# FFN phase of a fused cross-attention and LoRA-MoE kernel: start-up semaphore credits, zeroing of the LoRA-down accumulator, and waits ahead of the down-projection adds

A Trainium2 kernel in raw Bass, reviewed for correctness before it was run.

## The reference

~~~python
import numpy as np
import jax
import jax.numpy as jnp
def _softmax(x, axis=-1):
    return jax.nn.softmax(x, axis=axis)
def _gelu(x):
    return jax.nn.gelu(x, approximate=True)
def _silu(x):
    return jax.nn.silu(x)
def _sigmoid(x):
    return jax.nn.sigmoid(x)
def _layernorm(x, axis=-1, eps=1e-05):
    m = jnp.mean(x, axis=axis, keepdims=True)
    v = jnp.var(x, axis=axis, keepdims=True)
    return (x - m) / jnp.sqrt(v + eps)
def _scatter_add(tgt, idx, src, axis=0):
    return tgt.at[idx].add(src)
def _segment_sum(src, seg, n):
    return jax.ops.segment_sum(src, seg, n)
kernel_name = 'mk_xattn_ffn_d1_seqx_r4_c2f571'
def setup_inputs(seed: int=0):
    np.random.seed(seed)
    _w = jnp.asarray
    def _rec_inputs():
        import jax
        import jax.numpy as jnp
        _rk = jax.random.key(seed)
        x = -0.000125 + 0.9999 * jax.random.normal(jax.random.fold_in(_rk, 1), (8, 512, 512), jnp.float32)
        _lenS = 512 - jax.random.randint(jax.random.fold_in(_rk, 7), (8,), 0, max(1, 512 // 4) + 1, jnp.int32)
        _lenS2 = 64 - jax.random.randint(jax.random.fold_in(_rk, 8), (8,), 0, max(1, 64 // 4) + 1, jnp.int32)
        _ctx_2048P = jax.random.normal(jax.random.fold_in(_rk, 11), (8, 16, 512), jnp.float32)
        _ctx_2048c = jax.random.dirichlet(jax.random.fold_in(_rk, 511), 0.3 * jnp.ones((16,), jnp.float32), (8, 64))
        _ctx_2048t = jnp.einsum('bsk,bkd->bsd', _ctx_2048c, _ctx_2048P)
        _ctx_2048t = _ctx_2048t * jax.lax.rsqrt(jnp.mean(jnp.square(_ctx_2048t)) + 1e-12) * 0.953939
        ctx_2048 = 0.00222621 + 0.99962 * (_ctx_2048t + 0.3 * jax.random.normal(jax.random.fold_in(_rk, 611), (8, 64, 512), jnp.float32))
        itok_Sx4_0_63 = jax.random.randint(jax.random.fold_in(_rk, 12), (512, 4), 0, 64, jnp.int32)
        return (x, ctx_2048, itok_Sx4_0_63)
    x, ctx_2048, itok_Sx4_0_63 = _rec_inputs()
    def _L0_xattn_setup():
        import math
        import jax, jax.numpy as jnp
        import numpy as np
        B, S, D, N, K, TOPK = (4, 1024, 512, 64, 4, 2)
        key = jax.random.key(seed)
        k0, k1, k2, k3, k4 = jax.random.split(key, 5)
        token_states = jax.random.normal(k0, (B, S, D), dtype=jnp.float32)
        set_states = jax.random.normal(k1, (B, N, D), dtype=jnp.float32)
        desc_router = jax.random.normal(k2, (N, D), dtype=jnp.float32)
        token_to_sets = jax.random.randint(k3, (S, K), 0, N)
        bound = 1.0 / math.sqrt(D)
        W_q = jax.random.uniform(k4, (D, D), jnp.float32, -bound, bound)
        b_q = jnp.zeros((D,), jnp.float32)
        return {'token_states': token_states, 'set_states': set_states, 'desc_router': desc_router, 'W_q': W_q, 'b_q': b_q, 'token_to_sets': token_to_sets}
    _L0_xattn_all = _L0_xattn_setup()
    _L0_xattn_in = {k: v for k, v in _L0_xattn_all.items() if k in ('desc_router', 'W_q', 'b_q')}
    del _L0_xattn_all
    def _L0_ffn_setup():
        import jax, jax.numpy as jnp
        import numpy as np
        B, S, H, F, E, R, K = (2, 256, 512, 1792, 8, 32, 2)
        def _gather_slot(a_all, e):
            return jnp.take_along_axis(a_all, e[:, None, None], axis=1)[:, 0]
        key = jax.random.key(seed)
        ks = jax.random.split(key, 12)
        sc = 0.02
        n = lambda k, shape, s: jax.random.normal(k, shape, dtype=jnp.float32) * s
        return {'hidden_states': n(ks[0], (B, S, H), 1.0), 'Wg': n(ks[1], (E, H), sc), 'W1': n(ks[2], (F, H), sc), 'W2': n(ks[3], (H, F), sc), 'W3': n(ks[4], (F, H), sc), 'A1': n(ks[5], (E, R, H), sc), 'B1': n(ks[6], (E, F, R), sc), 'A2': n(ks[7], (E, R, F), sc), 'B2': n(ks[8], (E, H, R), sc), 'A3': n(ks[9], (E, R, H), sc), 'B3': n(ks[10], (E, F, R), sc)}
    _L0_ffn_all = _L0_ffn_setup()
    _L0_ffn_in = {k: v for k, v in _L0_ffn_all.items() if k in ('Wg', 'W1', 'W2', 'W3', 'A1', 'B1', 'A2', 'B2', 'A3', 'B3')}
    del _L0_ffn_all
    return {'x': x, 'ctx_2048': ctx_2048, 'itok_Sx4_0_63': itok_Sx4_0_63, 'L0_xattn_desc_router': _L0_xattn_in['desc_router'], 'L0_xattn_W_q': _L0_xattn_in['W_q'], 'L0_xattn_b_q': _L0_xattn_in['b_q'], 'L0_ffn_Wg': _L0_ffn_in['Wg'], 'L0_ffn_W1': _L0_ffn_in['W1'], 'L0_ffn_W2': _L0_ffn_in['W2'], 'L0_ffn_W3': _L0_ffn_in['W3'], 'L0_ffn_A1': _L0_ffn_in['A1'], 'L0_ffn_B1': _L0_ffn_in['B1'], 'L0_ffn_A2': _L0_ffn_in['A2'], 'L0_ffn_B2': _L0_ffn_in['B2'], 'L0_ffn_A3': _L0_ffn_in['A3'], 'L0_ffn_B3': _L0_ffn_in['B3']}
def reference(x, ctx_2048, itok_Sx4_0_63, L0_xattn_desc_router, L0_xattn_W_q, L0_xattn_b_q, L0_ffn_Wg, L0_ffn_W1, L0_ffn_W2, L0_ffn_W3, L0_ffn_A1, L0_ffn_B1, L0_ffn_A2, L0_ffn_B2, L0_ffn_A3, L0_ffn_B3):
    import jax
    import jax.numpy as jnp
    def _L0_xattn_ref(token_states, set_states, desc_router, W_q, b_q, token_to_sets):
        import math
        import jax, jax.numpy as jnp
        import numpy as np
        B, S, D, N, K, TOPK = (4, 1024, 512, 64, 4, 2)
        batch, seq_len, d = token_states.shape
        num_sets = set_states.shape[1]
        scale = 1.0 / math.sqrt(d)
        q = jnp.einsum('bsd,ed->bse', token_states, W_q) + b_q
        scores = jnp.einsum('bse,ne->bsn', q, desc_router) * scale
        valid = token_to_sets >= 0
        mask = ((token_to_sets[:, :, None] == jnp.arange(num_sets)[None, None, :]) & valid[:, :, None]).any(axis=1)
        neg_inf = jnp.array(-jnp.inf, scores.dtype)
        scores = jnp.where(mask[None, :, :], scores, neg_inf)
        topk_vals, topk_idx = jax.lax.top_k(scores, TOPK)
        b_i = jnp.arange(batch)[:, None, None]
        s_i = jnp.arange(seq_len)[None, :, None]
        scores = jnp.full_like(scores, neg_inf).at[b_i, s_i, topk_idx].set(topk_vals)
        weights = jax.nn.softmax(scores, axis=-1)
        return jnp.einsum('bsn,bnd->bsd', weights, set_states)
    def _L0_ffn_ref(hidden_states, Wg, W1, W2, W3, A1, B1, A2, B2, A3, B3):
        import jax, jax.numpy as jnp
        import numpy as np
        B, S, H, F, E, R, K = (2, 256, 512, 1792, 8, 32, 2)
        def _gather_slot(a_all, e):
            return jnp.take_along_axis(a_all, e[:, None, None], axis=1)[:, 0]
        b, s, h = hidden_states.shape
        x = hidden_states.reshape(-1, h)
        nE = Wg.shape[0]
        logits = x @ Wg.T
        probs = jax.nn.softmax(logits.astype(jnp.float32), axis=-1)
        rw, sel = jax.lax.top_k(probs, K)
        rw = (rw / rw.sum(axis=-1, keepdims=True)).astype(x.dtype)
        base1 = x @ W1.T
        base3 = x @ W3.T
        a1_all = jnp.einsum('th,erh->ter', x, A1)
        a3_all = jnp.einsum('th,erh->ter', x, A3)
        out = jnp.zeros_like(x)
        for k in range(K):
            e = sel[:, k]
            mask = jax.nn.one_hot(e, nE, dtype=x.dtype)
            a1 = _gather_slot(a1_all, e)
            a3 = _gather_slot(a3_all, e)
            lora1 = jnp.einsum('ter,efr->tf', mask[:, :, None] * a1[:, None, :], B1)
            lora3 = jnp.einsum('ter,efr->tf', mask[:, :, None] * a3[:, None, :], B3)
            x1 = base1 + lora1
            x3 = base3 + lora3
            x2 = jax.nn.silu(x1) * x3
            down = x2 @ W2.T
            a2_all = jnp.einsum('tf,erf->ter', x2, A2)
            a2 = _gather_slot(a2_all, e)
            lora2 = jnp.einsum('ter,ehr->th', mask[:, :, None] * a2[:, None, :], B2)
            out = out + (down + lora2) * rw[:, k:k + 1]
        return out.reshape(b, s, h)
    x = x + _L0_xattn_ref(_layernorm(x, axis=-1), ctx_2048, L0_xattn_desc_router, L0_xattn_W_q, L0_xattn_b_q, itok_Sx4_0_63)
    x = x + _L0_ffn_ref(_layernorm(x, axis=-1), L0_ffn_Wg, L0_ffn_W1, L0_ffn_W2, L0_ffn_W3, L0_ffn_A1, L0_ffn_B1, L0_ffn_A2, L0_ffn_B2, L0_ffn_A3, L0_ffn_B3)
    return x
_drawn_inputs = setup_inputs
def setup_inputs(seed=0):
    import zlib
    import numpy as np
    out = dict(_drawn_inputs(seed))
    spreads = {'L0_xattn_b_q': (0.0, 0.1)}
    factors = {'L0_ffn_Wg': 6.432,
     'L0_ffn_A1': 8.0,
     'L0_ffn_B1': 8.0,
     'L0_ffn_A2': 8.0,
     'L0_ffn_B2': 8.0,
     'L0_ffn_A3': 8.0,
     'L0_ffn_B3': 8.0}
    for name, (base, spread) in spreads.items():
        noise = np.random.default_rng([zlib.crc32(name.encode()), seed]).standard_normal(out[name].shape)
        drawn = base * np.exp(spread * noise) if base else spread * noise
        out[name] = jnp.asarray(drawn.astype(out[name].dtype))
    for name, factor in factors.items():
        out[name] = (out[name] * factor).astype(out[name].dtype)
    return out
~~~

## The kernel before

This version failed with a data race:

~~~text
RaceCondition: Single-core race (core 0)
WRITE(credit) without proper synchronization with prior op WRITE(credit) which is DVE instruction #665, but this WRITE is only synchronized with DVE instructions through #664.
Prior Instruction I-3428 : DVE Memset out=[dt.float32@credit_set:[[1, 128], [1, 1]]] mode=Const constant=0  update:S[dp_free]+=4
Current Instruction I-3429 : DVE Memset out=[dt.float32@credit_set:[[1, 128], [1, 1]]] mode=Const constant=0  update:S[silu1]+=2
~~~

Parts that the change does not touch are left out, as marked.

~~~python
import concourse.bass as bass
from concourse import mybir
from contextlib import ExitStack
P = 128
B, S, H, F = 8, 512, 512, 1792
N, TOK = 64, 4
E, R = 8, 32
ER = E * R
KC = H // P
TT = S // P
FC = F // P
AC = ER // P
GROUPS = FC // 2
UPC = 2 * KC * P + 2 * AC * P
DNC = H + ER
WCOLS = UPC + DNC
LORA = 2 * KC * P
SELR = 32
EPS = 1e-5
FAR = 3.0e38
SCALE = float(H) ** -0.5
f32 = mybir.dt.float32
# ... lines 23 to 25 left out
ALU = mybir.AluOpType
ACT = mybir.ActivationFunctionType
def build_front(nc, io, scratch, keep):
    w_scr, x1_scr, xt_scr, sel_scr = scratch
    A13h, A13l, B2h, B2l = keep
    with ExitStack() as ctx:
        def sb(name, shape, dt=f32):
            return ctx.enter_context(nc.sbuf_tensor(name, shape, dt))
        def sem(name):
            return ctx.enter_context(nc.semaphore(name))
# ... lines 36 to 83 left out
        pt = [ctx.enter_context(nc.psum_tensor(f"pt{i}", [P, 512], f32)) for i in range(5)]
        pm = ctx.enter_context(nc.psum_tensor("pm", [P, 512], f32))
        pc = [ctx.enter_context(nc.psum_tensor(f"pc{i}", [P, 512], f32)) for i in range(2)]
# ... lines 87 to 104 left out
        xn_done = sem("xn_done")
        xt_ready = sem("xt_ready")
        xt_done = sem("xt_done")
        sc_ready = sem("sc_ready")
# ... lines 109 to 119 left out
        NAT = [("W1", 0, H), ("W3", H, H), ("B1", 2 * H, ER), ("B3", 2 * H + ER, ER),
# ... lines 121 to 200 left out
        def _(pe):
# ... lines 202 to 254 left out
            def transposes(stage, b):
                for i in range(TT):
# ... lines 257 to 259 left out
                    for k in range(KC):
                        mm = pe.transpose(pt[i][:, k * P:(k + 1) * P], xn[:, i, k * P:(k + 1) * P], ident[:, :])
                    mm.then_inc(xt_ready, 1)
            def front(b):
                transposes(0, b)
# ... lines 265 to 303 left out
        def _(act):
            for bank in range(6):
                act.wait_ge(small_t, bank + 1)
                if bank < 4:
                    dst = A13h[:, bank // 2, 2 * (bank % 2):2 * (bank % 2) + 2, :].rearrange("p k c -> p (k c)")
                else:
                    dst = B2h[:, bank - 4, :]
                act.activation(dst, pt[bank % 4][:, :], ACT.Copy).then_inc(small_hi, 1)
            for c in range(FC):
                i, j = c // 2, c % 2
                if i >= 1:
                    act.wait_ge(ws_out[j], 16 * i)
                for t in (0, 2, 4):
                    act.wait_ge(wt_ready, 5 * c + t + 1)
                    lo, hi = 512 * t, min(512 * (t + 1), WCOLS)
                    act.activation(w_t[j][:, lo:hi], pt[t][:, 0:hi - lo], ACT.Copy).then_inc(wt_act, 1)
            def root(n):
                act.wait_ge(ve_done, n)
                act.activation(sd[:, :], ve[:, :], ACT.Sqrt).then_inc(sd_done, 1)
            def take(stage, b):
                dst = xt2 if stage else xt
                if stage and b >= 1:
                    act.wait_ge(xt_out, 16 * b)
                for i in range(TT):
                    act.wait_ge(xt_ready, 2 * TT * b + stage * TT + i + 1)
                    act.activation(dst[:, :, i * P:(i + 1) * P], pt[i][:, :].rearrange("p (k t) -> p k t", k=KC),
                                   ACT.Copy).then_inc(xt_done, 1)
            def expo(n, scale):
                act.wait_ge(gap_done, n)
                act.activation(eg[:, :], gap[:, :], ACT.Exp, scale=scale).then_inc(eg_done, 1)
            for b in range(B):
                root(2 * b + 1)
                take(0, b)
                expo(2 * b + 1, SCALE)
                act.wait_ge(wdt_ready, 2 * b + 1)
                act.activation(wd_t[:, :], pt[4][0:N, :], ACT.Copy).then_inc(wdt_done, 1)
                root(2 * b + 2)
                take(1, b)
                expo(2 * b + 2, 1.0)
                act.wait_ge(wdt_ready, 2 * b + 2)
                if b >= 1:
                    act.wait_ge(sel_out, 16 * b)
                act.activation(sel_t[:, :], pt[4][0:SELR, :], ACT.Copy).then_inc(wdt_done, 1)
        @block.vector
        def _(v):
            steps = [0]
            def link(ins):
                steps[0] += 1
                ins.then_inc(dve, 1)
                v.wait_ge(dve, steps[0])
            for bank in range(6):
                v.wait_ge(small_hi, bank + 1)
                if bank < 4:
                    at = (slice(None), bank // 2, slice(2 * (bank % 2), 2 * (bank % 2) + 2), slice(None))
                    h, lo = A13h[at].rearrange("p k c -> p (k c)"), A13l[at].rearrange("p k c -> p (k c)")
                else:
                    h, lo = B2h[:, bank - 4, :], B2l[:, bank - 4, :]
                v.tensor_tensor(lo, pt[bank % 4][:, :], h.bitcast(f32), ALU.subtract).then_inc(small_lo, 1)
            v.wait_ge(small_t, 7)
            v.tensor_copy(desc_t[:, :, :], pt[2][:, 0:KC * N].rearrange("p (k n) -> p k n", k=KC))
            v.tensor_copy(bq_col[:, :], pt[2][:, KC * (N + E):KC * (N + E) + KC])
            v.tensor_copy(wg_t[:, :, :], pt[2][:, KC * N:KC * N + KC * E].rearrange("p (k n) -> p k n", k=KC))\
             .then_inc(small_lo, 1)
            v.wait_ge(sw_ready, 1)
            v.tensor_copy(score_w[:, :, :], pm[:, 0:KC * N].rearrange("p (k n) -> p k n", k=KC))
            v.tensor_copy(score_b[:, :], pm[0:1, KC * N:KC * N + N]).then_inc(sw_done, 1)
            v.wait_ge(consts, 6)
            v.wait_ge(small_in, 16 * 11)
            link(v.tensor_copy(tok_f[:, :, :], tok_i[:, :, :]))
            iota_b = iota_set[:, :].unsqueeze(1).to_broadcast([P, TT, N])
            for k in range(TOK):
                tok_b = tok_f[:, :, k:k + 1].to_broadcast([P, TT, N])
                link(v.tensor_tensor((hit if k else member)[:, :, :], iota_b, tok_b, ALU.is_equal))
                if k:
                    link(v.tensor_tensor(member[:, :, :], member[:, :, :], hit[:, :, :], ALU.max))
            link(v.tensor_scalar(penalty[:, :, :], member[:, :, :], 1.0, FAR, ALU.subtract, ALU.mult))
            for c in range(FC):
                i, j = c // 2, c % 2
                if i >= 1:
                    v.wait_ge(ws_out[j], 16 * i)
                for t in (1, 3):
                    v.wait_ge(wt_ready, 5 * c + t + 1)
                    v.tensor_copy(w_t[j][:, 512 * t:512 * (t + 1)], pt[t][:, :]).then_inc(wt_dve, 1)
            def norm(src, n):
                for i in range(TT):
                    ins = v.bn_stats(bn[:, i, :], src[:, i, :])
                link(ins)
                for i in range(TT):
                    ins = v.bn_aggr(mv[:, i, :], bn[:, i, :])
                link(ins)
                steps[0] += 1
                v.tensor_scalar(ve[:, :], mv[:, :, 1], EPS, None, ALU.add).then_inc(ve_done, 1)
                steps[0] -= 1
                v.wait_ge(sd_done, n)
                link(v.reciprocal(rs[:, :], sd[:, :]))
                link(v.tensor_tensor(nt[:, :], rs[:, :], rs[:, :], ALU.mult))
                link(v.tensor_tensor(nt[:, :], nt[:, :], ve[:, :], ALU.mult))
                link(v.tensor_scalar(nt[:, :], nt[:, :], -0.5, 1.5, ALU.mult, ALU.add))
                link(v.tensor_tensor(rs[:, :], rs[:, :], nt[:, :], ALU.mult))
                if n >= 2:
                    v.wait_ge(xt_ready, TT * (n - 1))
                for i in range(TT):
                    v.tensor_scalar(xn[:, i, :], src[:, i, :], mv[:, i, 0:1], rs[:, i:i + 1],
                                    ALU.subtract, ALU.mult).then_inc(xn_done, 1)
            def two_best(vals, iota, width, n, dst0, dst1):
                for i in range(TT):
                    ins = v.max(best[:, i, :], vals[:, i, :])
                link(ins)
                v.tensor_tensor(gap[:, :], best[:, :, 1], best[:, :, 0], ALU.subtract).then_inc(gap_done, 1)
                for i in range(TT):
                    ins = v.max_index(bidx[:, i, :], best[:, i, :], vals[:, i, :])
                link(ins)
                link(v.tensor_copy(bidx_f[:, :, :], bidx[:, :, :]))
                it = iota[:, :].unsqueeze(1).to_broadcast([P, TT, width])
                v.tensor_tensor(dst0, it, bidx_f[:, :, 0:1].to_broadcast([P, TT, width]), ALU.is_equal)
                link(v.tensor_tensor(dst1, it, bidx_f[:, :, 1:2].to_broadcast([P, TT, width]), ALU.is_equal))
                v.wait_ge(eg_done, n)
                link(v.tensor_scalar(den[:, :], eg[:, :], 1.0, None, ALU.add))
                link(v.reciprocal(w2v[:, 0, :], den[:, :]))
                link(v.tensor_tensor(w2v[:, 1, :], eg[:, :], w2v[:, 0, :], ALU.mult))
            for b in range(B):
                v.wait_ge(x_loaded, 16 * (b + 1))
                norm(x_in, 2 * b + 1)
                v.wait_ge(sc_ready, 2 * b + 1)
                link(v.tensor_tensor(sc[:, :, :], pm[:, 0:TT * N].rearrange("p (i n) -> p i n", i=TT),
                                     penalty[:, :, :], ALU.add))
                two_best(sc, iota_set, N, 2 * b + 1, oh[:, 0, :, :], oh[:, 1, :, :])
                for s in range(2):
                    ins = v.tensor_tensor(oh[:, s, :, :], oh[:, s, :, :],
                                          w2v[:, s, :].unsqueeze(2).to_broadcast([P, TT, N]), ALU.mult)
                link(ins)
                v.tensor_tensor(wd[:, :, :], oh[:, 0, :, :], oh[:, 1, :, :], ALU.add).then_inc(wd_done, 1)
                if b >= 1:
                    v.wait_ge(x1_out, 16 * b)
                for i in range(TT):
                    v.wait_ge(mix_ready, TT * b + i + 1)
                    v.tensor_tensor(x1[:, i, :], pc[i % 2][:, :], x_in[:, i, :], ALU.add).then_inc(x1_done, 1)
                v.wait_ge(x1_done, TT * (b + 1))
                norm(x1, 2 * b + 2)
                v.wait_ge(sc_ready, 2 * b + 2)
                link(v.tensor_copy(lg[:, :, :], pm[:, 0:TT * E].rearrange("p (i n) -> p i n", i=TT)))
                if b >= 1:
                    v.wait_ge(wdt_ready, 2 * b)
                two_best(lg, iota_exp, E, 2 * b + 2, sel[:, :, 0:E], sel[:, :, E:2 * E])
                v.tensor_tensor(sel[:, :, 2 * E:3 * E], sel[:, :, E:2 * E], sel[:, :, 0:E], ALU.subtract)
                v.tensor_copy(sel[:, :, 3 * E:3 * E + 2], w2v[:, :, :].rearrange("p s i -> p i s")).then_inc(wd_done, 1)
def build_ffn(nc, out, scratch, keep):
    w_scr, x1_scr, xt_scr, sel_scr = scratch
    A13h, A13l, B2h, B2l = keep
    with ExitStack() as ctx:
        def sb(name, shape, dt=f32):
            return ctx.enter_context(nc.sbuf_tensor(name, shape, dt))
        def sem(name):
            return ctx.enter_context(nc.semaphore(name))
        def pair(name, shape, dt=f32):
            return [sb(f"{name}{j}", shape, dt) for j in range(2)]
        up_raw, dn_raw = pair("up_raw", [P, UPC]), pair("dn_raw", [P, DNC])
        up_hi, up_lo = pair("up_hi", [P, UPC], f32r), pair("up_lo", [P, UPC], f32r)
        dn_hi, dn_lo = pair("dn_hi", [P, DNC], f32r), pair("dn_lo", [P, DNC], f32r)
        xt_raw = sb("xt_raw", [P, KC, S])
        xt_hi = sb("xt_hi", [P, KC, S], f32r)
        xt_lo = sb("xt_lo", [P, KC, S], f32r)
        am_hi = sb("am_hi", [P, 2, 2, AC, S], f32r)
        am_lo = sb("am_lo", [P, 2, 2, AC, S], f32r)
        mask = sb("mask", [P, 3, AC, S])
        rw = sb("rw", [P, 2, S])
        gate0, gate1 = pair("gate0_", [P, S]), pair("gate1_", [P, S])
        pq, sq = pair("pq", [P, S]), pair("sq", [P, S])
        p_hi, p_lo = pair("p_hi", [P, S], f32r), pair("p_lo", [P, S], f32r)
        s_hi, s_lo = pair("s_hi", [P, S], f32r), pair("s_lo", [P, S], f32r)
        credit = sb("credit", [P, 1])
        acc = sb("acc", [P, TT, H])
        g_acc = sb("g_acc", [P, 2, AC, S])
        x1p = [ctx.enter_context(nc.psum_tensor(f"x1p{j}", [P, S], f32)) for j in range(2)]
        x3p = [ctx.enter_context(nc.psum_tensor(f"x3p{j}", [P, S], f32)) for j in range(2)]
        dp = [ctx.enter_context(nc.psum_tensor(f"dp{i}", [P, 512], f32)) for i in range(4)]
        up_in = [sem(f"up_in{j}") for j in range(2)]
        dn_in = [sem(f"dn_in{j}") for j in range(2)]
        up_hi_done = [sem(f"up_hi_done{j}") for j in range(2)]
        dn_hi_done = [sem(f"dn_hi_done{j}") for j in range(2)]
        up_ready = [sem(f"up_ready{j}") for j in range(2)]
        dn_ready = [sem(f"dn_ready{j}") for j in range(2)]
        xt_in, xt_hi_done, xt_ready = sem("xt_in"), sem("xt_hi_done"), sem("xt_split")
        mask_in, acc_in = sem("mask_in"), sem("acc_in")
        dp_ready, dp_free = sem("dp_ready"), sem("dp_free")
        ah_done, al_done = sem("ah_done"), sem("al_done")
        am0, am1 = sem("am0"), sem("am1")
        x1a, x3a, x1b, x3b = sem("x1a"), sem("x3a"), sem("x1b"), sem("x3b")
        silu0, silu1 = sem("silu0"), sem("silu1")
        p_done, q_done, s_done = sem("p_done"), sem("q_done"), sem("s_done")
        ph, sh, pl, sl = sem("ph"), sem("sh"), sem("pl"), sem("sl")
        g_done, gh, gl = sem("g_done"), sem("gh"), sem("gl")
        g_zero, y_out = sem("g_zero"), sem("y_out")
        dve, dve_g = sem("dve2"), sem("dve_g")
        block = ctx.enter_context(nc.Block())
        DPB = 4 + 8 * GROUPS + 4
        MASK_DMAS = 3 * E + 2
        @block.sync
        def _(sp):
            def load(sem_free, need, dst, src, sem_in):
                need = sp.snap(need)
                sp.wait_ge(sem_free, need)
                sp.dma_start(dst, src).then_inc(sem_in, 16)
            sp.dma_start(up_raw[0][:, :], w_scr[0, :, 0:UPC]).then_inc(up_in[0], 16)
            with sp.Fori(0, B) as b:
                load(xt_ready, KC * b + 1, xt_raw[:, :, :], xt_scr[b, :, :, :], xt_in)
                need = sp.snap(AC * b + 1)
                sp.wait_ge(gl, need)
                for m in range(3):
                    for e in range(E):
                        a, r0 = e // (P // R), (e % (P // R)) * R
                        sp.dma_start(mask[r0:r0 + R, m, a, :], sel_scr[b, m * E + e, :].partition_broadcast(R))\
                          .then_inc(mask_in, 16)
                for s in range(2):
                    sp.dma_start(rw[:, s, :], sel_scr[b, 3 * E + s, :].partition_broadcast(P)).then_inc(mask_in, 16)
                load(y_out, 16 * b + 16, acc[:, :, :], x1_scr[b, :, :, :], acc_in)
                with sp.Fori(0, GROUPS) as g:
                    q1 = sp.snap(b * GROUPS + g + 1)
                    load(up_ready[1], q1, up_raw[1][:, :], w_scr[sp.snap(2 * g + 1), :, 0:UPC], up_in[1])
                    for j in range(2):
                        load(dn_ready[j], q1, dn_raw[j][:, :], w_scr[sp.snap(2 * g + j), :, UPC:WCOLS], dn_in[j])
                    load(up_ready[0], q1, up_raw[0][:, :], w_scr[sp.snap(2 * g + 2), :, 0:UPC], up_in[0])
        @block.gpsimd
        def _(pool):
            def up_split(j, n):
                pool.wait_ge(up_hi_done[j], n)
                pool.tensor_tensor(up_lo[j][:, :], up_raw[j][:, :], up_hi[j][:, :].bitcast(f32), ALU.subtract)\
                    .then_inc(up_ready[j], 1)
            def dn_split(j, n):
                pool.wait_ge(dn_hi_done[j], n)
                pool.tensor_tensor(dn_lo[j][:, :], dn_raw[j][:, :], dn_hi[j][:, :].bitcast(f32), ALU.subtract)\
                    .then_inc(dn_ready[j], 1)
            up_split(0, 1)
            with pool.Fori(0, B) as b:
                pool.wait_ge(gl, AC * b + 1)
                pool.memset(g_acc[:, :, :, :], 0.0).then_inc(g_zero, 1)
                pool.wait_ge(mask_in, 16 * MASK_DMAS * (b + 1))
                for t in range(2 * AC):
                    m, a = t // AC, t % AC
                    pool.wait_ge(al_done, b * 2 * AC + (t + 1))
                    for dst, src in ((am_hi, gate0), (am_lo, gate1)):
                        ins = pool.tensor_tensor(dst[:, m, 1, a, :], src[t % 2][:, :], mask[:, 2, a, :], ALU.mult)
                    ins.then_inc(am1, 1)
                with pool.Fori(0, GROUPS) as g:
                    q = b * GROUPS + g
                    up_split(1, q + 1)
                    up_split(0, q + 2)
                    dn_split(0, q + 1)
                    dn_split(1, q + 1)
        @block.scalar
        def _(act):
            def up_split(j, n):
                act.wait_ge(up_in[j], 16 * n)
                act.activation(up_hi[j][:, :], up_raw[j][:, :], ACT.Copy).then_inc(up_hi_done[j], 1)
            def dn_split(j, n):
                act.wait_ge(dn_in[j], 16 * n)
                act.activation(dn_hi[j][:, :], dn_raw[j][:, :], ACT.Copy).then_inc(dn_hi_done[j], 1)
            def group(b, g):
                q = b * GROUPS + g
                n = q * 2
                for j in range(2):
                    act.wait_ge(x1a, n + (j + 1))
                    act.activation(gate0[j][:, :], x1p[j][:, :], ACT.Silu).then_inc(silu0, 1)
                    if j == 0:
                        up_split(1, q + 1)
                    act.wait_ge(x1b, n + (j + 1))
                    act.activation(gate1[j][:, :], x1p[j][:, :], ACT.Silu).then_inc(silu1, 1)
                    if j == 0:
                        act.wait_ge(dp_ready, b * DPB + g * 8 + 4)
                    act.wait_ge(p_done, n + (j + 1))
                    act.activation(p_hi[j][:, :], pq[j][:, :], ACT.Copy).then_inc(ph, 1)
                    act.wait_ge(s_done, n + (j + 1))
                    act.activation(s_hi[j][:, :], sq[j][:, :], ACT.Copy).then_inc(sh, 1)
                    if j == 0:
                        up_split(0, q + 2)
                        dn_split(0, q + 1)
                        dn_split(1, q + 1)
            up_split(0, 1)
            with act.Fori(0, B) as b:
                act.wait_ge(xt_in, 16 * (b + 1))
                for k in range(KC):
                    act.activation(xt_hi[:, k, :], xt_raw[:, k, :], ACT.Copy).then_inc(xt_hi_done, 1)
                for t in range(2 * AC):
                    act.wait_ge(dp_ready, b * DPB + (t + 1))
                    if t >= 2:
                        act.wait_ge(am0, b * 2 * AC + (t - 1))
                        act.wait_ge(am1, b * 2 * AC + (t - 1))
                    act.activation(gate0[t % 2][:, :].bitcast(f32r), dp[t][:, :], ACT.Copy).then_inc(ah_done, 1)
                act.wait_ge(am1, 2 * AC * (b + 1))
                with act.Fori(0, GROUPS) as g:
                    group(b, g)
                for a in range(AC):
                    act.wait_ge(g_done, b * AC + (a + 1))
                    act.activation((p_hi, s_hi)[a][0][:, :], g_acc[:, 0, a, :], ACT.Copy).then_inc(gh, 1)
                act.wait_ge(dp_free, b * DPB + (DPB + 4))
                act.dma_start(out[b, :, :].rearrange("(i p) h -> p i h", p=P), acc[:, :, :]).then_inc(y_out, 16)
            act.wait_ge(y_out, 16 * B + 16)
        @block.vector
        def _(v):
            v.memset(credit[:, :], 0.0).then_inc(dp_free, 4)
            v.memset(credit[:, :], 0.0).then_inc(silu1, 2)
            v.memset(credit[:, :], 0.0).then_inc(q_done, 2)
            v.memset(credit[:, :], 0.0).then_inc(up_ready[1], 1)
            v.memset(credit[:, :], 0.0).then_inc(dn_ready[0], 1)
            v.memset(credit[:, :], 0.0).then_inc(dn_ready[1], 1)
            v.memset(credit[:, :], 0.0).then_inc(gl, 1)
            v.memset(credit[:, :], 0.0).then_inc(xt_ready, 1)
            v.memset(credit[:, :], 0.0).then_inc(y_out, 16)
            def down_adds(b, g):
                for t in range(8):
                    v.wait_ge(dp_ready, b * DPB + g * 8 + (4 + t + 1))
                    to = acc[:, t, :] if t < TT else g_acc[:, (t - TT) // AC, (t - TT) % AC, :]
                    v.tensor_tensor(to, dp[t % 4][:, :], to, ALU.add).then_inc(dp_free, 1)
            def group(b, g, down):
                n = b * FC + g * 2
                for j in range(2):
                    v.wait_ge(silu0, n + (j + 1))
                    v.tensor_tensor(gate0[j][:, :], gate0[j][:, :], rw[:, 0, :], ALU.mult).then_inc(dve, 1)
                    v.wait_ge(dve, n * 2 + (2 * j + 1))
                    v.wait_ge(x3a, n + (j + 1))
                    v.tensor_tensor(pq[j][:, :], x3p[j][:, :], gate0[j][:, :], ALU.mult).then_inc(p_done, 1)
                    if down and j == 0:
                        down_adds(b, g - 1)
                    v.wait_ge(silu1, n + (j + 3))
                    v.tensor_tensor(gate1[j][:, :], gate1[j][:, :], rw[:, 1, :], ALU.mult).then_inc(dve, 1)
                    v.wait_ge(dve, n * 2 + (2 * j + 2))
                    v.wait_ge(x3b, n + (j + 1))
                    v.tensor_tensor(sq[j][:, :], x3p[j][:, :], gate1[j][:, :], ALU.mult).then_inc(q_done, 1)
                    v.wait_ge(q_done, n + (j + 3))
                    v.tensor_tensor(sq[j][:, :], sq[j][:, :], pq[j][:, :], ALU.add).then_inc(s_done, 1)
                    v.wait_ge(ph, n + (j + 1))
                    v.tensor_tensor(p_lo[j][:, :], pq[j][:, :], p_hi[j][:, :].bitcast(f32), ALU.subtract)\
                     .then_inc(pl, 1)
                    v.wait_ge(sh, n + (j + 1))
                    v.tensor_tensor(s_lo[j][:, :], sq[j][:, :], s_hi[j][:, :].bitcast(f32), ALU.subtract)\
                     .then_inc(sl, 1)
            with v.Fori(0, B) as b:
                for k in range(KC):
                    v.wait_ge(xt_hi_done, b * KC + (k + 1))
                    v.tensor_tensor(xt_lo[:, k, :], xt_raw[:, k, :], xt_hi[:, k, :].bitcast(f32), ALU.subtract)\
                     .then_inc(xt_ready, 1)
                v.wait_ge(mask_in, 16 * MASK_DMAS * (b + 1))
                for t in range(2 * AC):
                    m, a = t // AC, t % AC
                    v.wait_ge(ah_done, b * 2 * AC + (t + 1))
                    v.tensor_tensor(gate1[t % 2][:, :].bitcast(f32r), dp[t][:, :], gate0[t % 2][:, :], ALU.subtract)\
                     .then_inc(dp_free, 1)
                    v.tensor_tensor(am_hi[:, m, 0, a, :], gate0[t % 2][:, :], mask[:, 0, a, :], ALU.mult)\
                     .then_inc(al_done, 1)
                    v.wait_ge(al_done, b * 2 * AC + (t + 1))
                    v.tensor_tensor(am_lo[:, m, 0, a, :], gate1[t % 2][:, :], mask[:, 0, a, :], ALU.mult)\
                     .then_inc(am0, 1)
                group(b, 0, False)
                v.wait_ge(g_zero, b + 1)
                v.wait_ge(acc_in, 16 * (b + 1))
                with v.Fori(1, GROUPS) as g:
                    group(b, g, True)
                down_adds(b, GROUPS - 1)
                v.wait_ge(dp_free, b * DPB + (4 + 4 + 8 * GROUPS))
                for a in range(AC):
                    v.tensor_tensor(g_acc[:, 0, a, :], g_acc[:, 0, a, :], mask[:, 1, a, :], ALU.mult)
                    ins = v.tensor_tensor(g_acc[:, 1, a, :], g_acc[:, 1, a, :], mask[:, 2, a, :], ALU.mult)
                ins.then_inc(dve_g, 1)
                v.wait_ge(dve_g, b + 1)
                for a in range(AC):
                    v.tensor_tensor(g_acc[:, 0, a, :], g_acc[:, 0, a, :], g_acc[:, 1, a, :], ALU.subtract)\
                     .then_inc(g_done, 1)
                for a in range(AC):
                    v.wait_ge(gh, b * AC + (a + 1))
                    ins = v.tensor_tensor((p_lo, s_lo)[a][0][:, :], g_acc[:, 0, a, :],
                                          (p_hi, s_hi)[a][0][:, :].bitcast(f32), ALU.subtract).then_inc(gl, 1)
                for i in range(TT):
                    v.wait_ge(dp_ready, b * DPB + (DPB - TT + i + 1))
                    v.tensor_tensor(acc[:, i, :], dp[i][:, :], acc[:, i, :], ALU.add).then_inc(dp_free, 1)
        @block.tensor
        def _(pe):
            def product(dst, pairs, start, stop, group_open=False):
                for x, (lh, ll, rh, rl) in enumerate(pairs):
                    for y, (lhs, rhs) in enumerate(((lh, rh), (lh, rl), (ll, rh))):
                        mm = pe.matmul(dst, lhs, rhs, start=start and x == 0 and y == 0,
                                       stop=stop and x == len(pairs) - 1 and y == 2, skip_group_check=True)
                return mm
            def base(j, m):
                at = m * KC * P
                return [(up_hi[j][:, at + k * P:at + (k + 1) * P], up_lo[j][:, at + k * P:at + (k + 1) * P],
                         xt_hi[:, k, :], xt_lo[:, k, :]) for k in range(KC)]
            def lora(j, m, s):
                at = LORA + m * AC * P
                return [(up_hi[j][:, at + a * P:at + (a + 1) * P], up_lo[j][:, at + a * P:at + (a + 1) * P],
                         am_hi[:, m, s, a, :], am_lo[:, m, s, a, :]) for a in range(AC)]
            def down(b, g):
                q = b * GROUPS + g
                pe.wait_ge(sl, q * 2 + 2)
                for j in range(2):
                    pe.wait_ge(dn_ready[j], q + 2)
                for t in range(8):
                    pe.wait_ge(dp_free, b * DPB + g * 8 + (4 + t + 1))
                    pairs = []
                    for j in range(2):
                        if t < TT:
                            c = slice(t * P, (t + 1) * P)
                            pairs.append((s_hi[j][:, c], s_lo[j][:, c], dn_hi[j][:, 0:H], dn_lo[j][:, 0:H]))
                        else:
                            a = (t - TT) % AC
                            c = slice(H + a * P, H + (a + 1) * P)
                            hi, lo = (s_hi, s_lo) if t < TT + AC else (p_hi, p_lo)
                            pairs.append((dn_hi[j][:, c], dn_lo[j][:, c], hi[j][:, :], lo[j][:, :]))
                    mm = product(dp[t % 4][:, :], pairs, True, True)
                    mm.then_inc(dp_ready, 1)
            def group(b, g, with_down):
                q = b * GROUPS + g
                n = q * 2
                for j in range(2):
                    first = isinstance(g, int) and j == 0
                    pe.wait_ge(up_ready[j], q + (1 + j))
                    pe.wait_ge(silu1, n + (j + 1))
                    product(x1p[j][:, :], base(j, 0), True, False)
                    if first:
                        pe.wait_ge(am0, b * 2 * AC + AC)
                    product(x1p[j][:, :], lora(j, 0, 0), False, True).then_inc(x1a, 1)
                    pe.wait_ge(q_done, n + (j + 1))
                    product(x3p[j][:, :], base(j, 1), True, False)
                    if first:
                        pe.wait_ge(am0, b * 2 * AC + 2 * AC)
                    product(x3p[j][:, :], lora(j, 1, 0), False, True).then_inc(x3a, 1)
                    if with_down and j == 0:
                        down(b, g - 1)
                    pe.wait_ge(silu0, n + (j + 1))
                    if first:
                        pe.wait_ge(am1, b * 2 * AC + 2 * AC)
                    product(x1p[j][:, :], lora(j, 0, 1), False, True).then_inc(x1b, 1)
                    pe.wait_ge(p_done, n + (j + 1))
                    product(x3p[j][:, :], lora(j, 1, 1), False, True).then_inc(x3b, 1)
            with pe.Fori(0, B) as b:
                for t in range(2 * AC):
                    m, a = t // AC, t % AC
                    if t == 0:
                        pe.wait_ge(xt_ready, b * KC + (KC + 1))
                    pe.wait_ge(dp_free, b * DPB + (t + 1))
                    c = slice(a * P, (a + 1) * P)
                    product(dp[t][:, :], [(A13h[:, m, k, c], A13l[:, m, k, c], xt_hi[:, k, :], xt_lo[:, k, :])
                                          for k in range(KC)], True, True).then_inc(dp_ready, 1)
                group(b, 0, False)
                with pe.Fori(1, GROUPS) as g:
                    group(b, g, True)
                down(b, GROUPS - 1)
                pe.wait_ge(gl, AC * b + (AC + 1))
                for i in range(TT):
                    pe.wait_ge(dp_free, b * DPB + (DPB - TT + i + 1))
                    c = slice(i * P, (i + 1) * P)
                    product(dp[i][:, :], [(hi[0][:, c], lo[0][:, c], B2h[:, a, :], B2l[:, a, :])
                                          for a, (hi, lo) in enumerate(((p_hi, p_lo), (s_hi, s_lo)))],
                            True, True).then_inc(dp_ready, 1)
def build(nc, io, out):
    def dram(name, shape):
        return nc.dram_tensor(name, shape, f32, kind="Internal").ap()
    scratch = (dram("w_scr", (FC + 1, P, WCOLS)), dram("x1_scr", (B, P, TT, H)),
               dram("xt_scr", (B, P, KC, S)), dram("sel_scr", (B, SELR, S)))
    with (nc.sbuf_tensor("A13h", [P, 2, KC, ER], f32r) as A13h, nc.sbuf_tensor("A13l", [P, 2, KC, ER], f32r) as A13l,
          nc.sbuf_tensor("B2h", [P, AC, H], f32r) as B2h, nc.sbuf_tensor("B2l", [P, AC, H], f32r) as B2l):
        keep = (A13h, A13l, B2h, B2l)
        build_front(nc, io, scratch, keep)
        build_ffn(nc, out, scratch, keep)
_INS = {"x": "x", "ctx_2048": "ctx", "itok_Sx4_0_63": "tok", "L0_xattn_desc_router": "desc", "L0_xattn_W_q": "W_q",
        "L0_xattn_b_q": "b_q", "L0_ffn_Wg": "Wg", "L0_ffn_W1": "W1", "L0_ffn_W2": "W2", "L0_ffn_W3": "W3",
        "L0_ffn_A1": "A1", "L0_ffn_B1": "B1", "L0_ffn_A2": "A2", "L0_ffn_B2": "B2", "L0_ffn_A3": "A3",
        "L0_ffn_B3": "B3"}
def kernel(**inputs):
    import numpy as _np
    import concourse.bacc as _bacc
    from concourse import mybir as _mybir
    from concourse.bass_utils import run_bass_kernel_spmd as _run
    nc = _bacc.Bacc("TRN2", target_bir_lowering=False, num_devices=1)
    arrays, io = {}, {}
    for name, short in _INS.items():
        a = _np.ascontiguousarray(inputs[name])
        arrays[f"in_{name}"] = a
        io[short] = nc.dram_tensor(f"in_{name}", a.shape, _mybir.dt.from_np(a.dtype), kind="ExternalInput").ap()
    out = nc.dram_tensor("out_0", (B, S, H), _mybir.dt.float32, kind="ExternalOutput").ap()
    build(nc, io, out)
    r = _run(nc, [arrays], core_ids=[0])
    return r.results[0]["out_0"]
~~~

## The change

The FFN phase runs as hand-synchronised loops on five engines. Buffers that start out free are announced by small Vector memsets that pre-load semaphores. This version gives each credit memset its own column of a 16-wide tile, so no two of them touch the same bytes. It also moves the GpSimd zeroing of `g_acc` behind the masked LoRA products, and puts the `g_zero` and `acc_in` waits inside `down_adds`, next to the first use of the accumulators.

~~~diff
--- before.py
+++ after.py
@@ -470,9 +470,9 @@
         gate0, gate1 = pair("gate0_", [P, S]), pair("gate1_", [P, S])
         pq, sq = pair("pq", [P, S]), pair("sq", [P, S])
         p_hi, p_lo = pair("p_hi", [P, S], f32r), pair("p_lo", [P, S], f32r)
         s_hi, s_lo = pair("s_hi", [P, S], f32r), pair("s_lo", [P, S], f32r)
-        credit = sb("credit", [P, 1])
+        credit = sb("credit", [P, 16])
         acc = sb("acc", [P, TT, H])
         g_acc = sb("g_acc", [P, 2, AC, S])
         x1p = [ctx.enter_context(nc.psum_tensor(f"x1p{j}", [P, S], f32)) for j in range(2)]
         x3p = [ctx.enter_context(nc.psum_tensor(f"x3p{j}", [P, S], f32)) for j in range(2)]
@@ -535,16 +535,16 @@
                     .then_inc(dn_ready[j], 1)
             up_split(0, 1)
             with pool.Fori(0, B) as b:
                 pool.wait_ge(gl, AC * b + 1)
-                pool.memset(g_acc[:, :, :, :], 0.0).then_inc(g_zero, 1)
                 pool.wait_ge(mask_in, 16 * MASK_DMAS * (b + 1))
                 for t in range(2 * AC):
                     m, a = t // AC, t % AC
                     pool.wait_ge(al_done, b * 2 * AC + (t + 1))
                     for dst, src in ((am_hi, gate0), (am_lo, gate1)):
                         ins = pool.tensor_tensor(dst[:, m, 1, a, :], src[t % 2][:, :], mask[:, 2, a, :], ALU.mult)
                     ins.then_inc(am1, 1)
+                pool.memset(g_acc[:, :, :, :], 0.0).then_inc(g_zero, 1)
                 with pool.Fori(0, GROUPS) as g:
                     q = b * GROUPS + g
                     up_split(1, q + 1)
                     up_split(0, q + 2)
@@ -599,18 +599,20 @@
                 act.dma_start(out[b, :, :].rearrange("(i p) h -> p i h", p=P), acc[:, :, :]).then_inc(y_out, 16)
             act.wait_ge(y_out, 16 * B + 16)
         @block.vector
         def _(v):
-            v.memset(credit[:, :], 0.0).then_inc(dp_free, 4)
-            v.memset(credit[:, :], 0.0).then_inc(silu1, 2)
-            v.memset(credit[:, :], 0.0).then_inc(q_done, 2)
-            v.memset(credit[:, :], 0.0).then_inc(up_ready[1], 1)
-            v.memset(credit[:, :], 0.0).then_inc(dn_ready[0], 1)
-            v.memset(credit[:, :], 0.0).then_inc(dn_ready[1], 1)
-            v.memset(credit[:, :], 0.0).then_inc(gl, 1)
-            v.memset(credit[:, :], 0.0).then_inc(xt_ready, 1)
-            v.memset(credit[:, :], 0.0).then_inc(y_out, 16)
+            v.memset(credit[:, 0:1], 0.0).then_inc(dp_free, 4)
+            v.memset(credit[:, 1:2], 0.0).then_inc(silu1, 2)
+            v.memset(credit[:, 2:3], 0.0).then_inc(q_done, 2)
+            v.memset(credit[:, 3:4], 0.0).then_inc(up_ready[1], 1)
+            v.memset(credit[:, 4:5], 0.0).then_inc(dn_ready[0], 1)
+            v.memset(credit[:, 5:6], 0.0).then_inc(dn_ready[1], 1)
+            v.memset(credit[:, 6:7], 0.0).then_inc(gl, 1)
+            v.memset(credit[:, 7:8], 0.0).then_inc(xt_ready, 1)
+            v.memset(credit[:, 8:9], 0.0).then_inc(y_out, 16)
             def down_adds(b, g):
+                v.wait_ge(g_zero, b + 1)
+                v.wait_ge(acc_in, 16 * (b + 1))
                 for t in range(8):
                     v.wait_ge(dp_ready, b * DPB + g * 8 + (4 + t + 1))
                     to = acc[:, t, :] if t < TT else g_acc[:, (t - TT) // AC, (t - TT) % AC, :]
                     v.tensor_tensor(to, dp[t % 4][:, :], to, ALU.add).then_inc(dp_free, 1)
@@ -653,10 +655,8 @@
                     v.wait_ge(al_done, b * 2 * AC + (t + 1))
                     v.tensor_tensor(am_lo[:, m, 0, a, :], gate1[t % 2][:, :], mask[:, 0, a, :], ALU.mult)\
                      .then_inc(am0, 1)
                 group(b, 0, False)
-                v.wait_ge(g_zero, b + 1)
-                v.wait_ge(acc_in, 16 * (b + 1))
                 with v.Fori(1, GROUPS) as g:
                     group(b, g, True)
                 down_adds(b, GROUPS - 1)
                 v.wait_ge(dp_free, b * DPB + (4 + 4 + 8 * GROUPS))
~~~

## The check

The check is the build for the chip, then a run in the instruction-level simulator with its race detector on. The run must end, and the outputs must be finite and agree with the reference within bounds. The ways it can end:

A. it passes
B. a data race: two accesses to the same memory (SBUF, PSUM or DRAM) that nothing orders, a PSUM bank conflict among them
C. a semaphore race: a wait that different increments can meet, or an increment or clear that is not ordered with a wait and can change what the wait sees
D. deadlock or hang: instructions wait on each other for ever, whether the build finds the cycle, the simulator stops, or the run times out
E. NaN or inf turns up in an output or on the way
F. wrong values: finite, but they differ from the reference by more than the check allows
G. a read of memory that was never written or still holds another tile's data, or an access out of bounds
H. the build refuses the kernel: no space, an operand or instruction that the hardware rules do not allow, or a check of the builder such as low-precision accumulation
I. the chip stops the program with an error

## The review, before the run

The reported race was between memset #665 and its successor. By count the front block issues 664 Vector instructions (48 + 8·77). The front therefore ran clean on that engine, while almost nothing of the FFN phase has run. All of that phase needs tracing.

**Credits.** `credit[:, 0:1]` to `credit[:, 8:9]` are nine disjoint columns of a 16-column tile, and nothing reads them. The reported WAW is gone. The tile grows by 60 bytes per partition. The FFN tiles plus the kept weights come to about 198 KiB, under the roughly 208 KiB usable. PSUM holds 2+2+4 one-bank tensors, exactly eight.

**g_acc.** Pool waits `gl >= AC*b+1`, which covers the Vector engine's last read of batch b-1 and, through `gh`, ScalarE's read. The memset then increments `g_zero`. `down_adds` waits `g_zero >= b+1` before its first add. GpSimd does not need Vector to pass `down_adds` before it reaches the memset, so the move makes no cycle.

**acc.** The load waits `y_out >= 16b+16`: 16 of credit plus 16 per finished store. `down_adds` waits `acc_in`. ScalarE stores after `dp_free >= 64b+68`. The final wait of 144 equals 16+8·16.

**dp banks.** DPB is 64. Vector frees 4+56+4 per batch, and PE signals the same count. For down at g=0, t=0 PE needs 64b+5, which is the free of `dp[0]` in the split stage. At g≥1, t=0 the needed count is the t=4 add of the previous group, again `dp[0]`. The closing products need 64b+61, the last group's t=4 add. Batch b+1 starts at 64(b+1)+1, the closing add of `dp[0]`.

**x1p/x3p.** With credit 2, `silu1 >= n+j+1` and `q_done >= n+j+1` each name the release of the same j one group earlier. The mid-group reads are closed by `silu0` and `p_done` before PE accumulates again. Every bank's first matmul has start set.

**Split weights.** `up_hi[1]` is rewritten after `x1a` of the current group, hence after PE's last use in the previous group. `up_hi[0]` is rewritten after `s_done`, which follows `x3b`. `dn_hi`, `p_hi` and `s_hi` wait `dp_ready >= b*DPB+g*8+4`, so the previous down has finished. `up_in[0]` reaches 16·57, matching the last `up_split(0, q+2)`. Index 2g+2 reaches 14 of 15 scratch rows.

**gate0/gate1 reuse.** In the split loop ScalarE waits `am0` and `am1` at t-1, which is two slots back. Before Silu it waits all of `am1`, whose last increment follows Vector's t=3 `am_hi`. The remaining reader of `gate1[1]` is covered by PE's `am0 >= 4b+4` before `x1b`.

**Same-engine Vector hazards.** The in-place gate products use `dve` (4q+2j+1, then +2), and `sq` uses `q_done`. The `g_acc` products use `dp_free` and `dve_g`. WAR on `pq` and `sq` is closed by the next `dve` self-wait.

**Mixed-writer semaphores.** On `silu1`, `up_ready[1]`, `dn_ready` and `y_out` the credit necessarily precedes the other engine's first increment. `mask_in` is awaited only at the full 26·16 total per batch, and the next batch's masks wait on `gl`.

**Deadlock.** PE's down of g-1 sits after `x3a`, and Vector's `down_adds` sits after the product that needs `x3a`. ScalarE's `p_hi` does not wait for `s_done`. Sync waits for the previous store only after the previous batch's loads are issued. No cycle found.

**Values.** The second slot adds mask1−mask0 times a. The down LoRA is mask1·(p+q) − (mask1−mask0)·p, which equals mask0·p + mask1·q. Weights fold in through `rw`, and the residual enters through `acc`. Three-product hi/lo splitting keeps near-fp32 accuracy. Every row of `mask` is filled.

**Least trust.** The hand-off through DRAM scratch deserves the least. The final waits on the front's stores, and the writing of row 14 of `w_scr`, are in parts not shown. Next come the f32r split values, which no run has yet checked.

A 0.69, B 0.11, C 0.03, D 0.04, E 0.02, F 0.06, G 0.02, H 0.02, I 0.01

Forecast: A

## The result

The version passed the check.

## Why

The version passed. The first place is decided by the earlier run.

**Credits.** The earlier version wrote nine times to one column of `credit`. The detector stopped at the second write, saying it was "only synchronized with DVE instructions through #664". Now `credit[:, 0:1]` to `credit[:, 8:9]` are nine disjoint ranges, and nothing reads them. The increments are unchanged. Two memsets sharing a column would bring the reported race back.

**`g_acc`.** GpSimd zeroes it only after `pool.wait_ge(gl, AC * b + 1)`. With the credit of 1 and two increments per batch, that follows the last reads of the batch before. `v.wait_ge(g_zero, b + 1)` in `down_adds` then stands ahead of the first add. Without that wait, the order would rest on increments that GpSimd makes after the zeroing, such as the `dn_ready[j]` count of `q + 2` that PE awaits in `down` (not run). The zeroing stands behind waits on `mask_in` and `al_done`, and neither needs an add of the same batch, so the move adds no cycle.

**`dp` banks.** A batch frees 4 + 56 + 4 = 64 times, which is `DPB`. For group g ≥ 1 at t = 0, PE waits for `b * DPB + g * 8 + 5`. Take off the credit of 4, the earlier batches and the four split frees. That leaves 8(g-1) + 5 adds, so the last of them is the t = 4 add of the previous group, which reads `dp[0]`. There PE's `sl` wait in `down` already follows those adds, because Vector makes them before its `s_lo` of the same group. At t = 4 the count names the t = 0 add of the same group, and one less would let PE overwrite `dp[0]` during that read (not run).

**`x1p` and `x3p`.** With a credit of 2, `pe.wait_ge(silu1, n + (j + 1))` and `pe.wait_ge(q_done, n + (j + 1))` wait for the reader of the same `j` one group earlier. The mid-group reads end before `silu0` and `p_done` let PE write again.

The second-slot products use start False after a product that ended with stop True. The Trainium skill, "PSUM — Partial Sum Buffer", says `last_mm` has no observable effect and the bits stay set until the next `first_mm`, so they add. The pass shows the simulator also gives the right sum. Passing start True there would have dropped the base term (not run).

**`acc`.** The load waits for `y_out` at 16b + 16, the credit plus every earlier store. The store waits for `dp_free` at 64b + 68, the last closing add. `v.wait_ge(acc_in, 16 * (b + 1))` precedes the adds.

**Numerics.** Slot 1 adds (mask1 - mask0) times the LoRA activations to the slot 0 sum. The closing step forms mask1·(p+q) - (mask1 - mask0)·p, which is mask0·p + mask1·q. The check accepted the values with hi/lo splitting.

**Not settled.** No run of a version with only the credit columns changed is shown. The old positions of the memset and the two waits also look ordered on paper, so the evidence does not show that moving them was needed. The error margin is not shown, and neither is any order of events other than the one simulated.

## On a chip

The pass does not show how the chip rounds the f32r copies and products on which the hi/lo splitting rests; nothing shown covers that. The code orders the `dp`, `x1p` and `x3p` banks by semaphores on the producing or reading instructions, which is the form the Trainium skill, "PSUM — Partial Sum Buffer", asks for, but no run on a chip is shown. The Trainium skill, "DMA: Bandwidth & Descriptors", also asks for a dedicated DMA semaphore that is 0 at its first DMA use; `y_out` starts from a Vector credit of 16, and the pass does not show how the chip takes that.

## The review in hindsight

The review forecast A and was right. The deciding step was to treat the old failure as cleared and then trace the rest of the FFN phase: "The front therefore ran clean on that engine, while almost nothing of the FFN phase has run." The count 48 + 8·77 = 664 holds, so memset #665 is the first credit.

Its bank arithmetic also holds: the t = 4 add is the one that releases `dp[0]`, and credit 2 points to the same `j` one group earlier. Its point that the credit comes first on semaphores with two writers answered the semaphore-race suspicion.

There is one real gap. On PSUM it said "Every bank's first matmul has start set", but it did not ask whether products issued with start False after stop True still accumulate. They do, because stop does not clear the written bits, and the review should have said so.

It also did not say that the old placement of the `g_acc` zeroing and its wait already looked ordered, so the reader is not told whether those two moves were needed.

## What to carry to other kernels

When instructions serve only to raise semaphores, give each its own bytes: the earlier run shows that two unordered writes by the Vector engine to the same bytes count as a race even when nobody reads them. After such a repair, trace everything behind the old stopping point, because that run says nothing about it. For each reused bank, subtract the credit and the earlier increments from the wait value, and check that the remaining count names the instruction that last read that bank, or a later compute instruction of the same engine.
